# A change to a kernel

A Trainium2 kernel in raw Bass. Each change is traced through the code before it is run; then its result is given, and at the end why.

## The inputs

From the reference program:

~~~python
kernel_name = 'mk_adaln_d1_jaxref_r8_7c14a1'
~~~

The reference program's inputs, by name, type and shape:

~~~text
L0_attn_x: float32 [8, 512, 128]
L0_attn_A: float32 [64, 64]
L0_attn_Bw: float32 [64, 128]
L0_attn_Bb: float32 [64]
L0_attn_Cw: float32 [128, 64]
L0_attn_Cb: float32 [128]
L0_attn_Dw: float32 [128, 128]
L0_attn_Db: float32 [128]
L0_attn_W_ih: float32 [384, 128]
L0_attn_b_ih: float32 [384]
L0_attn_W_hh: float32 [384, 128]
L0_attn_b_hh: float32 [384]
L0_attn_proj_w: float32 [128, 128]
L0_attn_proj_b: float32 [128]
L0_attn_gate_w: float32 [2, 128]
L0_attn_gate_b: float32 [2]
L0_ffn_gate_w: float32 [8, 128]
L0_ffn_w1: float32 [8, 128, 512]
L0_ffn_b1: float32 [8, 512]
L0_ffn_w2: float32 [8, 512, 128]
L0_ffn_b2: float32 [8, 128]
L0_c: float32 [8, 128]
L0_wmod: float32 [128, 768]
~~~

## The kernel

This version passes the check below. Parts that the changes do not touch are left out, as marked.

~~~python
import concourse.bass as bass
from concourse import mybir
from contextlib import ExitStack
F32 = mybir.dt.float32
BF16 = mybir.dt.bfloat16
I32 = mybir.dt.int32
U32 = mybir.dt.uint32
ALU = mybir.AluOpType
ACT = mybir.ActivationFunctionType
AX = mybir.AxisListType
P = 128
B = 8
T = 16
NT = 32
SSM = 64
E = 8
FC = 4
EPS = 1e-5
BANK = 512
# ... lines 20 to 35 left out
SIZE = [6, 6, 6, 6, 5, 3]
NG = len(SIZE)
FIRST = [sum(SIZE[:k]) for k in range(NG)]
GMAX = max(SIZE)
# ... lines 40 to 46 stand in the diff
BUSY_EARLY = (3, 4, 5, 6, 7, 9, 10, 14, 15)
BUSY_LATE = (1, 2, 3, 4, 5, 6, 7, 8, 9, 10, 14, 15)
LATE = 26
def group_of_tile(j):
    return max(k for k in range(NG) if FIRST[k] <= j)
def group_of_slot(n):
# ... lines 53 to 71 stand in the diff
        todo = []
        for n in range(SLOT0[k], SLOT0[k + 1]):
            todo += [("A", n), ("B", n - 1) if n > SLOT0[k] else None, ("C", n), ("D", n)]
        todo.append(("B", SLOT0[k + 1] - 1))
        u += 1
        for what in todo:
            while u < NT * T and u % T not in (BUSY_EARLY if u < LATE * T else BUSY_LATE):
# ... lines 79 to 83 left out
            if kind == "D" and n + 1 < SLOT0[k + 1]:
                x_at[u] = n + 1
            if kind == "C" and n > SLOT0[k]:
                y_at[u] = n - 1
            u += 1
        y_at[u] = SLOT0[k + 1] - 1
    return pair_at, x_at, y_at
PAIR_AT, X_AT, Y_AT = schedule()
Y_STEP = {n: u for u, n in Y_AT.items()}
def final_steps():
    gather, final, u, f = {}, {}, 0, 0
    for k in range(NG):
        done = Y_STEP[SLOT0[k + 1] - 1]
# ... lines 97 to 103 stand in the diff
            f = max(f + 1, u + (4 if u < NT * T else 8 if k < NG - 1 else 3))
            final[FIRST[k] + i] = f
    return gather, final
GATHER_AT, FINAL_AT = final_steps()
U_END = max(FINAL_AT.values()) + 4
def adaln_kernel(nc, x, silu_in, weights, ssm_weights, w1, b1, w2, b2, col_bias, bias_a, bias_b,
                 bias_const, const, out):
    ctx = ExitStack()
    with ctx:
        def sb(name, shape, dt=F32):
            return ctx.enter_context(nc.sbuf_tensor(name, shape, dt))
        def bank(name):
            return ctx.enter_context(nc.psum_tensor(name, [P, 512], F32))
        def sem(name):
            return ctx.enter_context(nc.semaphore(name))
        x_sb = sb("x_sb", [P, NT * P])
# ... lines 120 to 137 left out
        ones_bf = sb("ones_bf", [P, P], BF16)
# ... lines 139 to 145 left out
        zeros = sb("zeros", [P, BANK])
# ... lines 147 to 170 left out
        h2_ring = sb("h2_ring", [P, RING, P])
# ... lines 172 to 179 left out
        prob = sb("prob", [P, NT])
        score = sb("score", [P, E])
        top = sb("top", [P, 1])
        order_i = sb("order_i", [P, P], I32)
# ... lines 184 to 205 stand in the diff
        y_sb = sb("y_sb", [P, NBUF, P])
        yg = sb("yg", [P, 4, P])
        fin_g = sb("fin_g", [P, P])
        o_sb = sb("o_sb", [P, 2, P])
        nr_bank = [bank("nr_bank0"), bank("nr_bank1")]
        zs_bank = bank("zs_bank")
# ... lines 212 to 219 stand in the diff
        bias_step, ones_set, ws_cleared = sem("bias_step"), sem("ones_set"), sem("ws_cleared")
        ct_sig_done, ct_done, ct_ready = sem("ct_sig_done"), sem("ct_done"), sem("ct_ready")
        mod_filled, mod_copied, mod_step, mod_ready = (
            sem("mod_filled"), sem("mod_copied"), sem("mod_step"), sem("mod_ready"))
        s_ready, bank_filled, w_all_loaded = sem("s_ready"), sem("bank_filled"), sem("w_all_loaded")
        state_zeroed, zeros_set, ring_cleared = sem("state_zeroed"), sem("zeros_set"), sem("ring_cleared")
        h_hist_ready, s_hist_ready = sem("h_hist_ready"), sem("s_hist_ready")
        r_ready, z_ready, rn_ready, s_fac_ready = sem("r_ready"), sem("z_ready"), sem("rn_ready"), sem("s_fac_ready")
        sig_ready = sem("sig_ready")
        r_seeded, n_seeded, zs_seeded, seed_step = sem("r_seeded"), sem("n_seeded"), sem("zs_seeded"), sem("seed_step")
        pre_n_ready, hs_ready, tanh_ready, h_ready = (
            sem("pre_n_ready"), sem("hs_ready"), sem("tanh_ready"), sem("h_ready"))
        ve1_done, ve2_done, rs1_ready, rs2_ready = sem("ve1_done"), sem("ve2_done"), sem("rs1_ready"), sem("rs2_ready")
        ln1_step, h1_ready = sem("ln1_step"), sem("h1_ready")
        h1T_filled, h1T_ready = sem("h1T_filled"), sem("h1T_ready")
        y_filled, gates_ready, yr_ready, mix_ready = (
            sem("y_filled"), sem("gates_ready"), sem("yr_ready"), sem("mix_ready"))
        mixg_done, x1_ready, ln2_step = sem("mixg_done"), sem("x1_ready"), sem("ln2_step")
        h2_ready, h2T_filled, h2T_ready = sem("h2_ready"), sem("h2T_filled"), sem("h2T_ready")
        logits_filled, lmax_done, ld_ready, sp_ready = (
# ... lines 240 to 248 stand in the diff
        x_filled, xT_ready = sem("x_filled"), sem("xT_ready")
        w1a_ready, w1b_ready, relu_a_ready, relu_b_ready = (
            sem("w1a_ready"), sem("w1b_ready"), sem("relu_a_ready"), sem("relu_b_ready"))
        w2_done, y_ready, fin_step, o_ready, stored = (
            sem("w2_done"), sem("y_ready"), sem("fin_step"), sem("o_ready"),
            [sem("stored0"), sem("stored1")])
        def ge(eng, s, n):
            if n > 0:
                eng.wait_ge(s, n)
        def exists(tile):
            return 0 <= tile < NT
        def steps(step):
            for u in range(U_END):
                step(u, u // T, u // T % 2, u % T)
        def below(n, b, m):
            return len(range(b, n, m)) if n > b else 0
# ... lines 265 to 270 left out
        def z_cols(g, width=B):
            at = 2 * P + g % (2 * T) * B
            return zs_bank[:, at:min(at + width, 4 * P)]
        def s_cols(g, rows=P, width=B):
            at = g % (2 * T) * B
            return zs_bank[0:rows, at:at + width]
        def zs_tile(c):
            at = c % 2 * P
# ... lines 279 to 284 left out
        def _(eng):
# ... lines 286 to 295 left out
            eng.dma_start(bc_sb[:, :], bias_const[:, :]).then_inc(bias_loaded, 16)
            eng.dma_start(x_sb[:, 2 * P:], x[:, 2 * P:]).then_inc(x_loaded, 16)
            for part, at, n in ((w1, 0, FC * P), (w2, FC * P, FC * P), (b1, 2 * FC * P, FC), (b2, 2 * FC * P + FC, P)):
# ... lines 299 to 332 stand in the diff
                at = rows_at(k)
                if n >= NBUF:
# ... lines 335 to 343 stand in the diff
                    store_y(Y_AT[u - 1])
                for j in range(NT):
                    if u == FINAL_AT[j] + 3:
# ... lines 347 to 349 left out
            for q in range(2):
                eng.wait_ge(stored[q], 16 * NT // 2)
        @block.gpsimd
        def _(eng):
            eng.memset(zeros[:, :], 0.0).then_inc(zeros_set, 1)
# ... lines 355 to 359 left out
            eng.memset(z_fac[:, :, :, 0], 0.0).then_inc(state_zeroed, 1)
            eng.memset(z_fac[:, :, :, 1], -1.0).then_inc(state_zeroed, 1)
            eng.memset(s_ring[:, 1, T - 1, :], 0.0).then_inc(state_zeroed, 1)
# ... lines 363 to 368 stand in the diff
                ge(eng, ready, j)
                nc.gpsimd.tensor_tensor(ve[:, :], mv[:, 1:2], eps[:, :], ALU.add).then_inc(ve_done, 1)
                ge(eng, ve_done, j + 1)
# ... lines 372 to 405 stand in the diff
        def _(eng):
            eng.dma_start(w_sb[:, W_MOD:], weights[:, W_MOD:]).then_inc(m_loaded, 16)
            eng.wait_ge(zeros_set, 1)
            def clear(ring, first, end, width):
                nc.scalar.copy(ring[:, 1, first:end, :], zeros[:, 0:width].unsqueeze(1).to_broadcast(
                    [P, end - first, width])).then_inc(ring_cleared, 1)
# ... lines 412 to 414 left out
            clear(h_ring, 8, T - 1, 3 * HW)
            clear(s_ring, 0, 8, S_WIDE)
            for k in range(2):
                if k == 1:
                    clear(s_ring, 8, T - 1, S_WIDE)
# ... lines 420 to 422 left out
            def pre_transposed(j, q):
                ge(eng, h1T_filled, j + 1)
                nc.scalar.copy(h1T[:, q, :], work[:, 0:P]).then_inc(h1T_ready, 1)
# ... lines 426 to 434 left out
            def step(g, c, q, t):
# ... lines 436 to 481 left out
                if exists(j):
# ... lines 483 to 488 left out
                    if t == 9:
                        ge(eng, h2T_filled, j + 1)
                        nc.scalar.copy(h2T[:, 1 - q, :], work[:, 0:P]).then_inc(h2T_ready, 1)
# ... lines 492 to 499 left out
        def _(eng):
            nc.vector.memset(h_ring[:, 1, T - 1, :], 0.0).then_inc(state_zeroed, 1)
            nc.vector.memset(h_ring[:, 0, :, :], 0.0).then_inc(state_zeroed, 1)
            eng.wait_ge(ct_sig_done, 1)
            nc.vector.tensor_tensor(ct_sig[:, :], ct_sig[:, :], ct_sb[:, :], ALU.mult).then_inc(ct_done, 1)
            eng.wait_ge(ct_done, 1)
            nc.vector.tensor_copy(ct_tok[:, :].rearrange("p (t b) -> p t b", b=B),
                                  ct_sig[:, :].unsqueeze(1).to_broadcast([P, T, B])).then_inc(ct_ready, 1)
            def layer_norm(j, st, mv, rs, xc, scale, shift, out, step, rs_ready, ready, part):
# ... lines 509 to 514 left out
                if part == 2:
                    ge(eng, step, 3 * j + 2)
                    nc.vector.scalar_tensor_tensor(out=xc[:, :], in0=xs, scalar=mv[:, 0:1], in1=scale,
                                                   op0=ALU.subtract, op1=ALU.mult).then_inc(step, 1)
                if part == 3:
                    ge(eng, step, 3 * j + 3)
                    ge(eng, rs_ready, j + 1)
                    nc.vector.scalar_tensor_tensor(out=out, in0=xc[:, :], scalar=rs[:, 0:1], in1=shift,
                                                   op0=ALU.mult, op1=ALU.add).then_inc(ready, 1)
            def pre(j, part):
                if part == 3:
                    ge(eng, h1T_filled, j)
                layer_norm(j, st1, mv1, rs1, xc1, mod_ca, mod_sa, h1[:, :], ln1_step, rs1_ready, h1_ready, part)
# ... lines 528 to 534 stand in the diff
            for part in range(2):
                pre(0, part)
            eng.wait_ge(s_loaded, 32)
            eng.wait_ge(zeros_set, 1)
            nc.vector.tensor_tensor(gate_bias[:, :], cb_sb[:, CB_IH:CB_IH + 3], cb_sb[:, CB_HH:CB_HH + 3],
                                    ALU.add).then_inc(seed_step, 1)
            eng.wait_ge(seed_step, 1)
            nc.vector.tensor_scalar(r_seed[:, :], zeros[:, 0:P], gate_bias[:, 0:1], None, ALU.add).then_inc(seed_step, 1)
            seed_n = n_seed[:, :].rearrange("p (c k) -> p c k", k=2)
            for g in range(2):
                nc.vector.tensor_scalar(zs_seed[:, g * P:(g + 1) * P], zeros[:, 0:P], gate_bias[:, 2 - g:3 - g], None,
                                        ALU.add).then_inc(seed_step, 1)
                nc.vector.tensor_scalar(seed_n[:, :, g], zeros[:, 0:P], cb_sb[:, CB_N + g:CB_N + g + 1], None,
                                        ALU.add).then_inc(seed_step, 1)
            eng.wait_ge(seed_step, SEED_STEPS)
            eng.wait_ge(mod_copied, 1)
            nc.vector.tensor_scalar(mod_ca, mod_ca, 1.0, None, ALU.add).then_inc(mod_step, 1)
# ... lines 552 to 563 left out
            nc.vector.tensor_scalar(mod_cb, mod_cb, 1.0, None, ALU.add).then_inc(mod_step, 1)
            nc.vector.tensor_scalar(ms, gates, 0.0, 2.0, ALU.is_ge, ALU.mult).then_inc(mod_step, 1)
            nc.vector.scalar_tensor_tensor(out=ma, in0=gates, scalar=-1.0, in1=gates,
                                           op0=ALU.mult, op1=ALU.max).then_inc(mod_step, 1)
# ... lines 568 to 570 left out
            nc.vector.scalar_tensor_tensor(out=gates, in0=ms, scalar=-1.0, in1=ma,
                                           op0=ALU.add, op1=ALU.mult).then_inc(mod_ready, 1)
# ... lines 573 to 575 left out
            def bias_part(n):
# ... lines 577 to 585 left out
                if what == 1 and k == 0:
                    nc.vector.tensor_scalar(bias_bf[:, :], part_b[:, :], mask, None, ALU.mult).then_inc(bias_step, 1)
                if what == 1 and k > 0:
                    nc.vector.scalar_tensor_tensor(out=bias_bf[:, :], in0=part_b[:, :], scalar=mask,
                                                   in1=bias_bf[:, :], op0=ALU.mult, op1=ALU.add).then_inc(bias_step, 1)
                if what == 2:
                    nc.vector.tensor_tensor(part_f[:, :], part_f[:, :], part_b[:, :],
                                            ALU.subtract).then_inc(bias_step, 1)
            def route(j, jq, t):
                if t == 10:
                    ge(eng, logits_filled, j + 1)
                    nc.vector.reduce_max(lmax[:, :], work[:, 0:E], AX.X).then_inc(lmax_done, 1)
                if t == 11:
                    ge(eng, lmax_done, j + 1)
                    nc.vector.tensor_scalar(ld[:, :], work[:, 0:E], lmax[:, 0:1], None,
                                            ALU.subtract).then_inc(ld_ready, 1)
                    ge(eng, ld_ready, j + 1)
                    nc.vector.scalar_tensor_tensor(out=score[:, :], in0=ld[:, :], scalar=0.0,
                                                   in1=const_sb[:, C_SCORE:C_SCORE + E],
                                                   op0=ALU.is_ge, op1=ALU.mult).then_inc(route_step, 1)
                if t == 12:
                    ge(eng, route_step, 5 * j + 1)
                    nc.vector.reduce_max(top[:, :], score[:, :], AX.X).then_inc(route_step, 1)
# ... lines 609 to 611 left out
                    nc.vector.tensor_tensor(ex[:, :], sp[:, :], rn[:, :], ALU.mult).then_inc(route_step, 1)
                if t == 13:
                    ge(eng, route_step, 5 * j + 5)
                    nc.vector.reciprocal(prob[:, j:j + 1], esum[:, :]).then_inc(prob_done, 1)
                    nc.vector.tensor_scalar(onehot[:, j, :], score[:, :], top[:, 0:1], None,
                                            ALU.is_equal).then_inc(onehot_ready, 1)
            def route_sum(j):
                ge(eng, route_step, 5 * j + 4)
# ... lines 620 to 675 stand in the diff
                if g == 0:
                    eng.wait_ge(mod_ready, 1)
                if g == T:
                    eng.wait_ge(x_loaded, 16)
                    eng.wait_ge(ring_cleared, 4)
                pq, pt = (q, t - 1) if t else (1 - q, T - 1)
                k = t % 2
                if exists(c):
                    ge(eng, rn_ready, 2 * g + 2)
                    pairs = nr_bank[q][:, 2 * t * B:2 * (t + 1) * B]
                    nc.vector.tensor_tensor_scan(pairs, r_fac[:, k, :, :].rearrange("p b k -> p (b k)"), pairs,
                                                 0.0, ALU.mult, ALU.add).then_inc(pre_n_ready, 1)
                if 0 < g <= NT * T:
                    ge(eng, s_fac_ready, g)
                    nc.vector.tensor_tensor(s_ring[0:SSM, pq, pt, 0:B], s_fac[0:SSM, 0, :], s_fac[0:SSM, 1, :],
                                            ALU.mult).then_inc(hs_ready, 1)
# ... lines 692 to 698 left out
                if g in Y_AT:
# ... lines 700 to 702 left out
                    nc.vector.tensor_tensor(y_sb[:, n % NBUF, :], y_bank[:, 0:P], bx2[:, n % NBUF, :],
                                            ALU.add).then_inc(y_ready, 1)
                if exists(c):
                    ge(eng, tanh_ready, g + 1)
                    nc.vector.tensor_tensor_scan(h_ring[:, q, t, 0:3 * B],
                                                 z_fac[:, k, :, :].rearrange("p b m -> p (b m)"),
                                                 nhn[:, k, :, :].rearrange("p b m -> p (b m)"),
                                                 0.0, ALU.mult, ALU.add).then_inc(h_ready, 1)
                    ge(eng, h_ready, g + 1)
# ... lines 712 to 716 left out
                if PAIR_AT.get(g, " ")[0] in "AC":
                    kind, n = PAIR_AT[g]
                    h = kind == "C"
                    ge(eng, w1b_ready, 2 * n + h + 1)
# ... lines 721 to 732 stand in the diff
                    if t == 0:
                        pre(c + 1, 0)
                        pre(c + 1, 1)
# ... lines 736 to 738 left out
                if exists(j):
                    xs = x_sb[:, j * P:(j + 1) * P]
                    if t == 4:
                        ge(eng, yr_ready, j + 1)
                        nc.vector.scalar_tensor_tensor(out=mix[:, :], in0=work[:, Y_S:Y_S + P],
                                                       scalar=g_sb[:, 0:1], in1=yr_sb[:, :],
                                                       op0=ALU.mult, op1=ALU.add).then_inc(mix_ready, 1)
                        ge(eng, mix_ready, j + 1)
                        nc.vector.tensor_tensor(mixg[:, :], mix[:, :], mod_ga, ALU.mult).then_inc(mixg_done, 1)
                    if t == 5:
                        ge(eng, mixg_done, j + 1)
                        nc.vector.tensor_tensor(xs, mixg[:, :], xs, ALU.add).then_inc(x1_ready, 1)
# ... lines 751 to 754 left out
                for j in range(NT):
                    if g == FINAL_AT[j]:
                        eng.wait_ge(yg_loaded[j % 4], 16 * (j // 4 + 1))
                        ge(eng, o_ready, j)
                        nc.vector.scalar_tensor_tensor(out=fin_g[:, :], in0=yg[:, j % 4, :], scalar=prob[:, j:j + 1],
                                                       in1=mod_gb, op0=ALU.mult, op1=ALU.mult).then_inc(fin_step, 1)
                        ge(eng, fin_step, j + 1)
                        ge(eng, stored[j % 2], 16 * (j // 2))
                        nc.vector.tensor_tensor(o_sb[:, j % 2, :], fin_g[:, :], x_sb[:, j * P:(j + 1) * P],
                                                ALU.add).then_inc(o_ready, 1)
            steps(step)
        @block.tensor
        def _(eng):
            mm = nc.tensor.matmul
            eng.wait_ge(zeros_set, 1)
            for filled in (nr_bank[0], nr_bank[1], zs_bank):
                last = mm(filled[:, :], zeros[:, 0:P], zeros[:, :], start=True, stop=True)
            last.then_inc(bank_filled, 1)
            eng.wait_ge(ct_ready, 1)
            eng.wait_ge(m_loaded, 16)
# ... lines 775 to 780 stand in the diff
                    nc.tensor.transpose(work[:, 0:P], h1[:, :], ident).then_inc(h1T_filled, 1)
                if part == 1:
                    ge(eng, n_seeded, 2 * j + 2)
                    ge(eng, h1T_ready, j + 1)
                    mm(n_pairs(q, 0, P)[:, :, 1], w_sb[:, W_IH + 2 * P:W_IH + 3 * P], h1T[:, q, :],
                       start=False, stop=True, skip_group_check=True)
                if part == 2:
                    ge(eng, r_seeded, j + 1)
                    mm(r_cols(q, 0, P), w_sb[:, W_IH:W_IH + P], h1T[:, q, :],
                       start=False, stop=True, skip_group_check=True)
                if part in (3, 4):
# ... lines 792 to 794 left out
                    mm(zs_tile(q)[:, g, :], w_sb[:, w:w + P], h1T[:, q, :], start=False, stop=True,
                       skip_group_check=True)
# ... lines 797 to 802 left out
            def state_space(g, pq, pt):
                return mm(s_cols(g, width=S_WIDE), ws_sb[:, 0:P], s_ring[:, pq, pt, :],
                          start=False, stop=True, skip_group_check=True)
            def hold_clock(u, width):
                ge(eng, xT_ready, sum(at < u for at in X_AT))
                mm(x_bank[:, 0:width], ident, w_sb[:, W_MOD:W_MOD + width], start=True, stop=True)
# ... lines 809 to 819 stand in the diff
                    b = n % NBUF
                    if kind in "AC":
                        h = kind == "C"
                        if not h:
                            eng.wait_ge(wx_loaded[b], 16 * (n // NBUF + 1))
                            ge(eng, xT_ready, n + 1)
                        at = 2 * h * P
                        ge(eng, relu_a_ready, 2 * n + h)
                        mm(hid_bank[0][:, 0:P], wx1[:, b, at:at + P], xT[:, n % 2, :],
                           start=True, stop=True).then_inc(w1a_ready, 1)
                        ge(eng, relu_b_ready, 2 * n + h)
                        mm(hid_bank[1][:, 0:P], wx1[:, b, at + P:at + 2 * P], xT[:, n % 2, :],
                           start=True, stop=True).then_inc(w1b_ready, 1)
                    else:
                        h = kind == "B"
                        at = 2 * h * P
# ... lines 836 to 842 left out
            def step(g, c, q, t):
# ... lines 844 to 848 left out
                if exists(c):
                    ge(eng, h_ready, g)
                    h = h_of(pq, pt, HW)
                    mm(r_cols(q, t, R_WIDE), w_sb[:, W_HH:W_HH + P], h[:, 0:R_WIDE],
                       start=False, stop=True, skip_group_check=True).then_inc(r_ready, 1)
                    if t == 4 and exists(c + 1):
                        ge(eng, r_seeded, c + 2)
                    mm(n_pairs(q, t, N_WIDE)[:, :, 0], w_sb[:, W_HH + 2 * P:W_HH + 3 * P], h[:, 0:N_WIDE],
                       start=False, stop=True, skip_group_check=True).then_inc(rn_ready, 1)
                    ge(eng, s_fac_ready, g)
                    z = z_cols(g, Z_WIDE)
                    mm(z, w_sb[:, W_HH + P:W_HH + 2 * P], h[:, 0:z.shape[1]],
                       start=False, stop=True, skip_group_check=True).then_inc(z_ready, 1)
                    if g not in PAIR_AT:
                        hold_clock(g, P if c > 0 and t in (0, 1, 2, 9, 10, 11, 12, 13) else 2 * P)
                j = c - 1
                if exists(j):
# ... lines 866 to 872 stand in the diff
                    if t == 1:
                        ge(eng, h_hist_ready, c)
                        mm(work[:, Y_R:Y_R + P], h_hist[:, :], w_sb[:, W_PROJ:W_PROJ + P],
                           start=False, stop=False)
                    if t == 2:
                        ge(eng, s_hist_ready, c)
                        mm(work[:, Y_S:Y_S + P], s_hist[:, :], ws_sb[:, P:2 * P],
                           start=False, stop=True).then_inc(y_filled, 1)
                    if t == 9:
                        ge(eng, h2_ready, j + 1)
                        if exists(c + 1):
                            ge(eng, h1T_ready, c + 2)
                        nc.tensor.transpose(work[:, 0:P], h2_ring[:, j % RING, :], ident).then_inc(h2T_filled, 1)
                    if t == 10:
                        ge(eng, h2T_ready, j + 1)
                        mm(work[:, 0:E], h2T[:, jq, :], w_sb[:, W_ROUTE:W_ROUTE + E],
                           start=True, stop=True).then_inc(logits_filled, 1)
                if exists(c + 1):
                    if t == 7:
# ... lines 892 to 913 stand in the diff
                if exists(c):
                    if t == 5 and exists(c + 1):
# ... lines 916 to 918 left out
                    if exists(c + 1) and t in (12, 13):
                        pre(c + 1, 1 - q, t - 9)
                    state_space(g, pq, pt).then_inc(s_ready, 1)
                if exists(c + 1) and t == 11:
# ... lines 923 to 925 left out
def kernel(**inputs):
# ... lines 927 to 931 left out
    def zeros(*shape):
# ... lines 933 to 946 left out
    def rows(*parts):
# ... lines 948 to 968 left out
~~~

## The check

Each version is built for the chip and then run in the instruction-level simulator with its race detector on. The run must end, and the outputs must be finite and agree with the reference within bounds. A version can fail by a data race, a semaphore race, a deadlock, NaN or inf, wrong values, a read of memory that it has not written, or a refusal by the build. The simulator fills memory that was never written with NaN and refuses most reads of bytes that still belong to an earlier tile.

## Change 1, to the kernel above

~~~diff
--- before.py
+++ after.py
@@ -40,7 +40,9 @@
 SMAX = GMAX + E - 1
 SLOT0 = [sum(SIZE[:k]) + k * (E - 1) for k in range(NG + 1)]
 NSLOT = SLOT0[NG]
-DISPATCH_STEPS = 11
+DISPATCH_STEPS = 10
+PLACE_STEPS = 5
+BLOCKS = -(-(E * GMAX + E - 1) // FC) * FC
 NBUF = 4
 RING = 12
 W_EXP = 2 * FC * P + FC + P
@@ -53,19 +55,22 @@
     return max(k for k in range(NG) if SLOT0[k] <= n)
 def last_tile(k):
     return FIRST[k] + SIZE[k] - 1
-def place_at(k, n):
+def place_at(j, n):
+    if n < 2:
+        return (j + 2) * T - 1
+    return (j + 2) * T + (n - 2 if j + 2 < NT else 0)
+def dispatch_at(k, n):
     at = (last_tile(k) + 2) * T
-    return at + (n if at < NT * T else n // 3)
-def scatter_at(k, i):
-    at = (last_tile(k) + 2) * T
-    return at + (9 + 2 * i if at < NT * T else 3 + i)
+    return at + (2 + n if at < NT * T else 1 + n // 3)
+def scatter_at(j):
+    return (j + 2) * T + (4 if j + 2 < NT else 0)
 def rows_at(k):
-    return scatter_at(k, SIZE[k] - 1) + 1
+    return dispatch_at(k, DISPATCH_STEPS - 1) + 1
 def schedule():
     pair_at, x_at, y_at = {}, {}, {}
     u = 0
     for k in range(NG):
-        u = max(u, rows_at(k) + 3)
+        u = max(u, rows_at(k) + 4)
         while u < NT * T and u % T not in BUSY_LATE:
             u += 1
         x_at[u] = SLOT0[k]
@@ -97,7 +102,7 @@
         for i in range(SIZE[k]):
             u = max(u + 1, done + (4 if k < NG - 1 else 1))
             if u < NT * T:
-                u += (5 - u) % T
+                u += (5 - u) % (T if k < 2 else T // 2)
             elif k < NG - 1:
                 u += 1
             gather[FIRST[k] + i] = u
@@ -184,22 +189,26 @@
         before = sb("before", [P, P], BF16)
         count_i = sb("count_i", [P, 16], I32)
         count = sb("count", [P, 16])
-        count_rows = sb("count_rows", [P, GMAX])
+        block_i = sb("block_i", [P, E * GMAX], I32)
+        block_row = sb("block_row", [P, E, GMAX])
         ones_e = sb("ones_e", [P, E])
         onehot = sb("onehot", [P, NT, E], BF16)
-        rank = sb("rank", [P, GMAX + 1, E])
+        row = sb("row", [P, E])
+        row_own = sb("row_own", [P, E])
+        next_row = sb("next_row", [P, NT, E])
         over = sb("over", [P, E, GMAX])
         n_slots = sb("n_slots", [P, E])
         end_slot = sb("end_slot", [P, E])
-        first_slot = sb("first_slot", [P, E])
-        row = sb("row", [P, GMAX, E])
-        row_own = sb("row_own", [P, GMAX, E])
-        pos_f = sb("pos_f", [P, GMAX])
+        pos_f = sb("pos_f", [P, 1])
         pos = sb("pos", [P, NT], U32)
         passed = sb("passed", [P, SMAX, E])
+        ended = sb("ended", [P, SMAX, E])
         expert_f = sb("expert_f", [P, SMAX])
+        first_f = sb("first_f", [P, SMAX])
+        block_f = sb("block_f", [P, SMAX])
         expert = sb("expert", [P, NG, SMAX], I32)
-        xs_sb = sb("xs_sb", [P, 2, SMAX, P])
+        place = sb("place", [P, NG, SMAX], I32)
+        xs_sb = sb("xs_sb", [P, NBUF, P])
         xT = sb("xT", [P, 2, P])
         hid_a = sb("hid_a", [P, 2, P])
         hid_b = sb("hid_b", [P, 2, P])
@@ -212,8 +221,7 @@
         hid_bank = [bank("hid_bank_a"), bank("hid_bank_b")]
         y_bank, x_bank = bank("y_bank"), bank("x_bank")
         work = bank("work")
-        hs = [nc.dram_tensor(f"hs{g}", (SMAX * P, P), F32) for g in range(2)]
-        ys = [nc.dram_tensor(f"ys{g}", (SMAX * P, P), F32) for g in range(2)]
+        rows = [nc.dram_tensor(f"rows{g}", (BLOCKS * P, P), F32) for g in range(3)]
         c_loaded, s_loaded, m_loaded = sem("c_loaded"), sem("s_loaded"), sem("m_loaded")
         x0_loaded, w_loaded, x_loaded = sem("x0_loaded"), sem("w_loaded"), sem("x_loaded")
         bias_loaded = sem("bias_loaded")
@@ -240,9 +248,9 @@
             sem("logits_filled"), sem("lmax_done"), sem("ld_ready"), sem("sp_ready"))
         route_step, prob_done, onehot_ready = sem("route_step"), sem("prob_done"), sem("onehot_ready")
         iota_set, tables_set = sem("iota_set"), sem("tables_set")
-        rank_filled, rank_read, dispatch = sem("rank_filled"), sem("rank_read"), sem("dispatch")
-        hs_zeroed = sem("hs_zeroed")
-        scattered, xs_loaded = [sem("scattered0"), sem("scattered1")], [sem("xs_loaded0"), sem("xs_loaded1")]
+        rank_filled, placed, dispatch = sem("rank_filled"), sem("placed"), sem("dispatch")
+        rows_zeroed = [sem(f"rows_zeroed{g}") for g in range(3)]
+        scattered, xs_loaded = [sem(f"scattered{g}") for g in range(3)], [sem(f"xs_loaded{b}") for b in range(NBUF)]
         wx_loaded = [sem(f"wx_loaded{b}") for b in range(NBUF)]
         y_stored = [sem(f"y_stored{b}") for b in range(NBUF)]
         yg_loaded = [sem(f"yg_loaded{b}") for b in range(4)]
@@ -299,34 +307,32 @@
                 eng.dma_start(w_all[:, :, at:at + n],
                               part[:, :].rearrange("p (e n) -> p e n", e=E)).then_inc(w_all_loaded, 16)
             eng.wait_ge(zeros_set, 1)
-            for g in range(2):
-                eng.dma_start(hs[g].ap().rearrange("(s p) d -> p s d", p=P),
-                              zeros[:, 0:P].unsqueeze(1).to_broadcast([P, SMAX, P])).then_inc(hs_zeroed, 16)
-            def load_rows(k):
-                g = k % 2
-                eng.wait_ge(scattered[g], 16 * sum(SIZE[i] for i in range(g, k + 1, 2)))
-                if k >= 2:
-                    ge(eng, x_filled, SLOT0[k - 1])
-                s = SIZE[k] + E - 1
-                eng.dma_start(xs_sb[:, g, 0:s, :],
-                              hs[g].ap()[0:s * P, :].rearrange("(s p) d -> p s d", p=P)).then_inc(xs_loaded[g], 16)
+            def zero_rows(g):
+                eng.dma_start(rows[g].ap().rearrange("(p s r) d -> p s (r d)", p=P, r=FC),
+                              zeros[:, :].unsqueeze(1).to_broadcast([P, BLOCKS // FC, BANK])
+                              ).then_inc(rows_zeroed[g], 16)
+            def blocks(k):
+                return rows[k % 3].ap().rearrange("(s p) d -> p s d", p=P)
+            zero_rows(0)
             def load_expert(n):
                 k, b = group_of_slot(n), n % NBUF
+                s = n - SLOT0[k]
                 ge(eng, y_ready, n - NBUF + 1)
                 eng.wait_ge(dispatch, DISPATCH_STEPS * (k + 1))
-                s = n - SLOT0[k]
-                e = eng.value_load(expert[0:1, k, s:s + 1], min_val=0, max_val=E - 1)
                 if n == 0:
                     eng.wait_ge(w_all_loaded, 64)
+                e = eng.value_load(expert[0:1, k, s:s + 1], min_val=0, max_val=E - 1)
                 eng.dma_start(wx[:, b:b + 1, :], w_all[:, bass.ds(e, 1), :]).then_inc(wx_loaded[b], 16)
+                if s == 0:
+                    eng.wait_ge(scattered[k % 3], 16 * sum(SIZE[i] for i in range(k % 3, k + 1, 3)))
+                at = eng.value_load(place[0:1, k, s:s + 1], min_val=0, max_val=BLOCKS - 1)
+                eng.dma_start(xs_sb[:, b:b + 1, :], blocks(k)[:, bass.ds(at, 1), :]).then_inc(xs_loaded[b], 16)
             def store_y(n):
                 k, b = group_of_slot(n), n % NBUF
-                if n == SLOT0[k] and k >= 2:
-                    for i in range(4):
-                        ge(eng, yg_loaded[i], 16 * below(FIRST[k - 1], i, 4))
+                s = n - SLOT0[k]
                 ge(eng, y_ready, n + 1)
-                s = n - SLOT0[k]
-                eng.dma_start(ys[k % 2].ap()[s * P:(s + 1) * P, :], y_sb[:, b, :]).then_inc(y_stored[b], 16)
+                at = eng.value_load(place[0:1, k, s:s + 1], min_val=0, max_val=BLOCKS - 1)
+                eng.dma_start(blocks(k)[:, bass.ds(at, 1), :], y_sb[:, b:b + 1, :]).then_inc(y_stored[b], 16)
             load_at = {}
             for n in range(NSLOT):
                 k = group_of_slot(n)
@@ -335,9 +341,9 @@
                     at = max(at, Y_STEP[n - NBUF] + 1)
                 load_at.setdefault(at, []).append(n)
             def step(u, c, q, t):
-                for k in range(NG):
-                    if u == rows_at(k):
-                        load_rows(k)
+                if t == 0 and c in (2, 6):
+                    ge(eng, h_ready, u)
+                    zero_rows(1 if c == 2 else 2)
                 for n in load_at.get(u, []):
                     load_expert(n)
                 if u - 1 in Y_AT:
@@ -363,6 +369,7 @@
             eng.memset(s_ring[:, 0, :, :], 0.0).then_inc(state_zeroed, 1)
             nc.gpsimd.iota(order_i[:, :], [[1, P]], base=0, channel_multiplier=-1).then_inc(iota_set, 1)
             nc.gpsimd.iota(count_i[:, :], [[1, 16]], base=0, channel_multiplier=0).then_inc(iota_set, 1)
+            nc.gpsimd.iota(block_i[:, :], [[P, E * GMAX]], base=0, channel_multiplier=0).then_inc(iota_set, 1)
             eng.wait_ge(zeros_set, 3)
             def rstd(j, mv, ve, rs, step, ve_done, ready):
                 ge(eng, step, 3 * j + 2)
@@ -372,34 +379,35 @@
                 nc.gpsimd.tensor_tensor(rs[:, :], ve[:, :], half[:, :], ALU.pow).then_inc(ready, 1)
             def index(tensor, j):
                 return bass.IndirectOffsetOnAxis(ap=tensor[:, j:j + 1], axis=0)
-            def scatter(k, i):
-                if k == 0 and i == 0:
-                    eng.wait_ge(hs_zeroed, 32)
-                if i == 0:
-                    ge(eng, xs_loaded[k % 2], 16 * (k // 2))
-                    eng.wait_ge(dispatch, DISPATCH_STEPS * k + 8)
-                j = FIRST[k] + i
-                nc.gpsimd.indirect_dma_start(hs[k % 2].ap(), index(pos, j),
-                                             h2_ring[:, j % RING, :], None).then_inc(scattered[k % 2], 16)
+            def scatter(j):
+                k = group_of_tile(j)
+                if j == FIRST[k]:
+                    eng.wait_ge(rows_zeroed[k % 3], 16)
+                    if k >= 3:
+                        for b in range(4):
+                            ge(eng, yg_loaded[b], 16 * below(FIRST[k - 2], b, 4))
+                eng.wait_ge(placed, PLACE_STEPS * (j + 1))
+                nc.gpsimd.indirect_dma_start(rows[k % 3].ap(), index(pos, j),
+                                             h2_ring[:, j % RING, :], None).then_inc(scattered[k % 3], 16)
             def gather(j):
                 k = group_of_tile(j)
                 for b in range(NBUF):
                     ge(eng, y_stored[b], 16 * below(SLOT0[k + 1], b, NBUF))
                 ge(eng, o_ready, j - 3)
                 nc.gpsimd.indirect_dma_start(yg[:, j % 4, :], None,
-                                             ys[k % 2].ap(), index(pos, j)).then_inc(yg_loaded[j % 4], 16)
+                                             rows[k % 3].ap(), index(pos, j)).then_inc(yg_loaded[j % 4], 16)
             rstd(0, mv1, ve1, rs1, ln1_step, ve1_done, rs1_ready)
             def step(u, c, q, t):
                 if t == 0 and exists(c + 1):
                     rstd(c + 1, mv1, ve1, rs1, ln1_step, ve1_done, rs1_ready)
                 if t == 6 and exists(c - 1):
                     rstd(c - 1, mv2, ve2, rs2, ln2_step, ve2_done, rs2_ready)
-                for k in range(NG):
-                    for i in range(SIZE[k]):
-                        if u == scatter_at(k, i):
-                            scatter(k, i)
                 for j in range(NT):
+                    if u == scatter_at(j):
+                        ge(eng, h_ready, min(u, NT * T))
+                        scatter(j)
                     if u == GATHER_AT[j]:
+                        ge(eng, h_ready, min(u, NT * T))
                         gather(j)
             steps(step)
         @block.scalar
@@ -528,7 +536,7 @@
             def post(j, part):
                 if part == 3 and j >= RING:
                     k = group_of_tile(j - RING)
-                    ge(eng, scattered[k % 2], 16 * sum(SIZE[i] for i in range(k % 2, k + 1, 2)))
+                    ge(eng, scattered[k % 3], 16 * sum(SIZE[i] for i in range(k % 3, k + 1, 3)))
                 layer_norm(j, st2, mv2, rs2, xc2, mod_cb, mod_sb, h2_ring[:, j % RING, :], ln2_step, rs2_ready, h2_ready,
                            part)
             eng.wait_ge(x0_loaded, 16)
@@ -620,56 +628,63 @@
                 nc.vector.reduce_sum(esum[:, :], ex[:, :], AX.X).then_inc(route_step, 1)
             def tables(n):
                 if n == 0:
-                    eng.wait_ge(iota_set, 2)
+                    eng.wait_ge(iota_set, 3)
                     nc.vector.tensor_scalar(before[:, :], order_i[:, :], 0.0, None, ALU.is_gt).then_inc(tables_set, 1)
+                if n == 1:
                     nc.vector.tensor_copy(count[:, :], count_i[:, :]).then_inc(tables_set, 1)
-                if n == 1:
-                    eng.wait_ge(tables_set, 3)
-                    nc.vector.tensor_scalar(count_rows[:, :], count[:, 0:GMAX], 128.0, None,
-                                            ALU.mult).then_inc(tables_set, 1)
+                    nc.vector.tensor_copy(block_row[:, :, :].rearrange("p e i -> p (e i)"),
+                                          block_i[:, :]).then_inc(tables_set, 1)
                 if n == 2:
                     eng.wait_ge(tables_set, 4)
-            def read_rank(k):
-                n = SIZE[k] + 1
-                ge(eng, rank_filled, k + 1)
-                ge(eng, dispatch, DISPATCH_STEPS * k)
-                nc.vector.tensor_copy(rank[:, 0:n, :], work[:, 0:n * E].rearrange("p (i e) -> p i e", e=E)
-                                      ).then_inc(rank_read, 1)
-            def place(k, n):
-                m, s, j = SIZE[k], SIZE[k] + E - 1, FIRST[k]
-                ge(eng, rank_read, k + 1)
+            def place_rows(j, n):
+                done = PLACE_STEPS * j
+                before_j = block_row[:, :, 0] if j in FIRST else next_row[:, j - 1, :]
+                if n == 0:
+                    ge(eng, rank_filled, j + 1)
+                    ge(eng, placed, done)
+                    nc.vector.tensor_tensor(row[:, :], before_j, work[:, 0:E], ALU.add).then_inc(placed, 1)
+                if n == 1:
+                    nc.vector.tensor_tensor(next_row[:, j, :], before_j, work[:, E:2 * E], ALU.add).then_inc(placed, 1)
+                if n == 2:
+                    ge(eng, placed, done + 2)
+                    nc.vector.tensor_tensor(row_own[:, :], row[:, :], onehot[:, j, :], ALU.mult).then_inc(placed, 1)
+                if n == 3:
+                    ge(eng, placed, done + 3)
+                    nc.vector.reduce_sum(pos_f[:, :], row_own[:, :], AX.X).then_inc(placed, 1)
+                if n == 4:
+                    ge(eng, placed, done + 4)
+                    nc.vector.tensor_copy(pos[:, j:j + 1], pos_f[:, :]).then_inc(placed, 1)
+            def lay_out(k, n):
+                m, s = SIZE[k], SIZE[k] + E - 1
+                ge(eng, placed, PLACE_STEPS * (last_tile(k) + 1))
                 ge(eng, dispatch, DISPATCH_STEPS * k + n)
                 if n == 0:
-                    nc.vector.tensor_tensor(over[:, :, 0:m], rank[:, m, :].unsqueeze(2).to_broadcast([P, E, m]),
-                                            count_rows[:, 0:m].unsqueeze(1).to_broadcast([P, E, m]),
-                                            ALU.is_gt).then_inc(dispatch, 1)
+                    nc.vector.tensor_tensor(over[:, :, 0:m],
+                                            next_row[:, last_tile(k), :].unsqueeze(2).to_broadcast([P, E, m]),
+                                            block_row[:, :, 0:m], ALU.is_gt).then_inc(dispatch, 1)
                 if n == 1:
                     nc.vector.reduce_sum(n_slots[:, :], over[:, :, 0:m], AX.X).then_inc(dispatch, 1)
                 if n == 2:
                     nc.vector.tensor_tensor_scan(end_slot[:, :], ones_e[:, :], n_slots[:, :], 0.0,
                                                  ALU.mult, ALU.add).then_inc(dispatch, 1)
+                ends = end_slot[:, :].unsqueeze(1).to_broadcast([P, s, E])
                 if n == 3:
-                    nc.vector.tensor_tensor(first_slot[:, :], end_slot[:, :], n_slots[:, :],
-                                            ALU.subtract).then_inc(dispatch, 1)
+                    nc.vector.tensor_tensor(passed[:, 0:s, :], ends, count[:, 0:s].unsqueeze(2).to_broadcast([P, s, E]),
+                                            ALU.is_le).then_inc(dispatch, 1)
                 if n == 4:
-                    nc.vector.scalar_tensor_tensor(out=row[:, 0:m, :],
-                                                   in0=first_slot[:, :].unsqueeze(1).to_broadcast([P, m, E]),
-                                                   scalar=128.0, in1=rank[:, 0:m, :],
-                                                   op0=ALU.mult, op1=ALU.add).then_inc(dispatch, 1)
+                    nc.vector.reduce_sum(expert_f[:, 0:s], passed[:, 0:s, :], AX.X).then_inc(dispatch, 1)
                 if n == 5:
-                    nc.vector.tensor_tensor(row_own[:, 0:m, :], row[:, 0:m, :], onehot[:, j:j + m, :],
-                                            ALU.mult).then_inc(dispatch, 1)
+                    nc.vector.tensor_tensor(ended[:, 0:s, :], passed[:, 0:s, :], ends, ALU.mult).then_inc(dispatch, 1)
                 if n == 6:
-                    nc.vector.reduce_sum(pos_f[:, 0:m], row_own[:, 0:m, :], AX.X).then_inc(dispatch, 1)
+                    nc.vector.reduce_max(first_f[:, 0:s], ended[:, 0:s, :], AX.X).then_inc(dispatch, 1)
                 if n == 7:
-                    nc.vector.tensor_copy(pos[:, j:j + m], pos_f[:, 0:m]).then_inc(dispatch, 1)
+                    nc.vector.scalar_tensor_tensor(out=block_f[:, 0:s], in0=expert_f[:, 0:s], scalar=float(GMAX),
+                                                   in1=first_f[:, 0:s], op0=ALU.mult,
+                                                   op1=ALU.subtract).then_inc(dispatch, 1)
                 if n == 8:
-                    nc.vector.tensor_tensor(passed[:, 0:s, :], end_slot[:, :].unsqueeze(1).to_broadcast([P, s, E]),
-                                            count[:, 0:s].unsqueeze(2).to_broadcast([P, s, E]),
-                                            ALU.is_le).then_inc(dispatch, 1)
+                    nc.vector.tensor_tensor(place[:, k, 0:s], block_f[:, 0:s], count[:, 0:s],
+                                            ALU.add).then_inc(dispatch, 1)
                 if n == 9:
-                    nc.vector.reduce_sum(expert_f[:, 0:s], passed[:, 0:s, :], AX.X).then_inc(dispatch, 1)
-                if n == 10:
                     nc.vector.tensor_scalar(expert[:, k, 0:s], expert_f[:, 0:s], float(E - 1), None,
                                             ALU.min).then_inc(dispatch, 1)
             def step(g, c, q, t):
@@ -721,12 +736,14 @@
                     nc.vector.tensor_scalar(hid_b[:, h, :], hid_bank[1][:, 0:P],
                                             bx1[:, n % NBUF, 2 * h + 1:2 * h + 2], 0.0,
                                             ALU.add, ALU.max).then_inc(relu_b_ready, 1)
+                for i in range(NT):
+                    for n in range(PLACE_STEPS):
+                        if g == place_at(i, n):
+                            place_rows(i, n)
                 for i in range(NG):
-                    if g == (last_tile(i) + 2) * T - 1:
-                        read_rank(i)
                     for n in range(DISPATCH_STEPS):
-                        if g == place_at(i, n):
-                            place(i, n)
+                        if g == dispatch_at(i, n):
+                            lay_out(i, n)
                 if exists(c - 1) and 10 <= t <= 13:
                     route(c - 1, 1 - q, t)
                 if exists(c + 1):
@@ -775,6 +792,8 @@
             for k in range(2):
                 mm(nr_bank[k][:, 0:3 * P], ct_tok[:, :], w_sb[:, W_MOD + k * 3 * P:W_MOD + (k + 1) * 3 * P],
                    start=False, stop=True, skip_group_check=True).then_inc(mod_filled, 1)
+            for _ in range(2):
+                mm(x_bank[:, :], zeros[:, 0:P], zeros[:, :], start=True, stop=True)
             def pre(j, q, part):
                 if part == 0:
                     ge(eng, h1_ready, j + 1)
@@ -809,11 +828,9 @@
             def experts(u):
                 if u in X_AT:
                     n = X_AT[u]
-                    k = group_of_slot(n)
-                    if n == SLOT0[k]:
-                        eng.wait_ge(xs_loaded[k % 2], 16 * (k // 2 + 1))
+                    eng.wait_ge(xs_loaded[n % NBUF], 16 * (n // NBUF + 1))
                     ge(eng, xT_ready, n)
-                    nc.tensor.transpose(x_bank[:, 0:P], xs_sb[:, k % 2, n - SLOT0[k], :],
+                    nc.tensor.transpose(x_bank[:, 0:P], xs_sb[:, n % NBUF, :],
                                         ident).then_inc(x_filled, 1)
                 if u in PAIR_AT:
                     kind, n = PAIR_AT[u]
@@ -866,7 +883,7 @@
                     jq = 1 - q
                     if t == 0:
                         ge(eng, ld_ready, j)
-                        ge(eng, rank_read, sum(last_tile(k) + 2 <= c for k in range(NG)))
+                        ge(eng, placed, PLACE_STEPS * (j - 1) + 2)
                         mm(work[:, 0:2 * P + 2], ones_tok, bias_bf[:, :],
                            start=True, stop=False)
                         mm(work[:, 0:P + 2], h1T[:, jq, :], w_sb[:, W_DG:W_DG + P + 2], start=False, stop=False)
@@ -892,22 +909,14 @@
                         ge(eng, mix_ready, c)
                         pre(c + 1, 1 - q, 0)
                 experts(g)
-                for k in range(NG):
-                    if g == (last_tile(k) + 1) * T + 14:
-                        j, m = FIRST[k], SIZE[k]
-                        ge(eng, onehot_ready, j + m)
-                        if k == 0:
-                            eng.wait_ge(tables_set, 4)
-                        mm(work[:, 0:m * E], before[:, :], onehot[:, j:j + m, :].rearrange("p i e -> p (i e)"),
-                           start=True, stop=False, skip_group_check=True)
-                        for i in range(m):
-                            for first, end in [(1, m), (m, m + 1)] if i == 0 else [(i + 1, m + 1)]:
-                                if end > first:
-                                    later = work[:, first * E:end * E].rearrange("p (i e) -> p i e", e=E)
-                                    last = mm(later, ones_bf[:, :],
-                                              onehot[:, j + i, :].unsqueeze(1).to_broadcast([P, end - first, E]),
-                                              start=False, stop=i == m - 1, skip_group_check=True)
-                        last.then_inc(rank_filled, 1)
+                if exists(c - 1) and t == 14:
+                    j = c - 1
+                    ge(eng, onehot_ready, c)
+                    if c == 1:
+                        eng.wait_ge(tables_set, 4)
+                    mm(work[:, 0:E], before[:, :], onehot[:, j, :], start=True, stop=True, skip_group_check=True)
+                    mm(work[:, E:2 * E], ones_bf[:, :], onehot[:, j, :],
+                       start=False, stop=True, skip_group_check=True).then_inc(rank_filled, 1)
                 if exists(c + 1) and t == 8:
                     ge(eng, rn_ready, 2 * g + 2)
                     pre(c + 1, 1 - q, 1)
~~~

### Trace

1. Hunks in order.
 - Constants: `DISPATCH_STEPS` 11→10, `PLACE_STEPS=5`, `BLOCKS=-(-(48+7)//4)*4=56`.
 - Step maps: `place_at`, `dispatch_at`, `scatter_at`, `rows_at`, a start offset of +4, gather spacing T//2 for k≥2.
 - SBUF: `block_i`, `block_row`, `next_row`, `ended`, `first_f`, `block_f`, `place`; `xs_sb` shrinks to NBUF slots.
 - DRAM: `hs`/`ys` become three `rows` tensors.
 - Semaphores: `placed`, `rows_zeroed[3]`, `scattered[3]`, `xs_loaded[4]`.
 - Sync: `zero_rows`, in-place load and store by `place`.
 - Pool: third iota, per-tile scatter, `h_ready` waits.
 - Vector: `post` wait, `tables`, `place_rows`, `lay_out`.
 - Tensor: two x_bank matmuls, per-slot `xs_loaded`, the `placed` wait, a per-tile rank in `work`.

2. Zeroing. `"(p s r) d -> p s (r d)"` with p=128, r=4 gives s=14=BLOCKS//FC and rows of 512=BANK, matching `zeros` broadcast. Every byte of 7168 rows is covered. `rows[0]` is issued at the start, `rows[1]` at step 32, `rows[2]` at 96; first scatters are at tiles 0 (36), 6 (132), 12 (228), each behind `rows_zeroed[k % 3]` ≥16.

3. Row arithmetic. `block_i` holds 128·i for i<48, so `block_row[:, e, 0]`=768e. Tile j adds its exclusive rank from `work[:, 0:E]`; `next_row` adds the totals in `work[:, E:2E]`. Summing against `onehot` gives 768e plus the rank in the group, at most 6143, exact in fp32. `over` counts i<m with 768e+count>768e+128i, which is ceil(count/128).

4. Slot arithmetic. For slot n, `expert_f` counts ended experts and `first_f` is the greatest end among them, zero if none. `place`=6e−first+n, the right block. For unused slots e=8: 48−total+n; n≤m+6 and total≥m give at most 54, below `max_val` 55. Those blocks are distinct and zeroed, and the expert index is clamped to 7. Values agree with the earlier mapping.

5. Rank in PSUM. Is the second matmul safe with start=False? The Trainium skill's PSUM page says the start matmul clears written bits over the whole bank in its quadrants, and a later one overwrites where the bit is clear. Columns 8–15 are clear, so they are overwritten. `rank_filled` rides on the second matmul. The write at t=14 follows `onehot_ready`, itself behind `route_step` 5j+5, so `ld` has already read `work`.

6. Next overwrite of `work`. At t=0 the tensor waits `placed` ≥ 5(j−1)+2. Both vector reads of tile j−1 run at `place_at`=(j+1)T−1, one step before g=cT. For c=2: ≥2, from step 31. For c=32: ≥152, from step 511. For tile 31 the rank is at 526 and the reads at 527. Reads and writes of the bank are separated; no cycle.

7. `placed` chain. n=0 waits 5j, n=2 waits 5j+2, then +3, +4. `before_j` is `next_row[j-1]`, covered by 5j. `lay_out` waits 5(last+1) and is traced after `place_rows` in the same step (group 0: step 114 for both). Each `dispatch` wait is 10k+n; expert and place are the last two, and Sync waits 10(k+1).

8. Tables. Vector gives `before`, `count`, `block_row`, three increments; the old code also had three and the same final 4, so one comes from a left-out line. The iota wait is 3 with three iotas. The first need has moved from step 110 to step 30. The calls of `tables` are not printed; were they after step 30, tensor and vector would block. No printed line shows that, so it stays an open risk.

9. Can a scatter wait on a later gather in the same Pool queue? Group 0: `rows_at`=124, x at 129, pairs from 131, nine per 16 steps. With 52 entries the last is at 218 and Y at 219 (223 if the `None` costs a step; that line is left out). Gathers: 229, 245, 261, 277, 293, 309. The scatter of tile 18 at 324 needs tiles <6. It closes in either case.

10. Group 1: x at 225, Y at 315 or 319, gathers 325…405; the scatter of tile 24 at 420 needs tiles <12. Group 2: x at 321, Y at 411 or 415, gathers 421, 429, …, 461; the scatter of tile 29 at 500 needs tiles <18. There tile 18's gather (493) shares `yg_loaded[2]`, but it waited `o_ready` 15, hence tile 14's final, which waited 64. No mixed count.

11. Tail. Group 3 gathers: 493, 501, 509, 517, 519, 521, before the scatter of tile 31 at 528. Tile 23's gather needs `o_ready` 20, vector step 505. Group 5: dispatch ends at 532, loads not before 533. Pool's `h_ready` waits are capped at 512, the total available, and ask only for earlier vector steps.

12. Removed waits. The `x_filled` guard on `xs_sb` is replaced by `ge(eng, y_ready, n - NBUF + 1)`: slot n−4's y implies its transpose. The old `ys` reuse guard is replaced by `yg_loaded` in `scatter`; those gathers waited every `y_stored`. Loads of group k+3 follow through `scattered[k % 3]`.

13. In-place store. Does `store_y(n)` overwrite a block before its load finishes? `y_ready` n+1 follows the experts' matmuls, which follow `xs_loaded[n % NBUF]`. Other slots use other blocks. The DMA page says transfers on one queue are unordered; here the semaphore chain orders the one true overlap. Load n+4 and store n overlap in time on different blocks, clean if real addresses are compared.

14. `h2_ring` reuse. Tile 12 waits `scattered[0]` 96, whose last scatter issues at 116. Tile 30 needs 192 there, last at 404, before c=31. No circular wait.

15. The x_bank matmuls are 512 fp32 wide, one bank, reading `zeros` already waited for, and precede any reader. Eight banks remain, semaphores grow by about five, and `xs_sb` shrinks by 11 KiB. Vector operands start at partition 0 with at most one PSUM input.

16. Weighing. No printed line yields a fault. The riskiest new access is the in-place block store, closed by `eng.wait_ge(xs_loaded[n % NBUF], 16 * (n // NBUF + 1))` behind `y_ready`. What remains is the unprinted time of `tables` and how dynamic DRAM slices are compared. The forecast is a pass.

Verdict before the run: it passes the check (chance of passing: 77 in 100).

### Result

The version passed the check.

## Why change 1 passed

A near version deadlocked:

~~~text
DeadlockException: Deadlock detected!
simulate(): machine quiescent with 39 timeline(s) still parked — deadlock:
  core 0 I-16447: parked on SemWait { wait: SyncWait { sync_type: semaphore, id: 141, ant_name: Some("rs2_ready"), wait_mode: sem_ge_imm, wait_value: Some(31), wait_reg: None }, receive_overhead_ns: 7 }
  core 0 I-23525: parked on SemWait { wait: SyncWait { sync_type: semaphore, id: 137, ant_name: Some("h_ready"), wait_mode: sem_ge_imm, wait_value: Some(505), wait_reg: None }, receive_overhead_ns: 29 }
[cut]
~~~

From that version to this one:

~~~diff
--- before.py
+++ after.py
@@ -103,5 +103,5 @@
             u = max(u + 1, done + (4 if k < NG - 1 else 1))
             if u < NT * T:
-                u += (5 - u) % T
+                u += (5 - u) % (T if k < 2 else T // 2)
             elif k < NG - 1:
                 u += 1
~~~

The easiest break is Pool's in-order queue. At `FIRST` tiles of groups 3 to 5, `scatter` waits for older gathers through `ge(eng, yg_loaded[b], 16 * below(FIRST[k - 2], b, 4))`. Those gathers are issued by the same queue, so each must come earlier in it.

The case that the two versions decide differently is tile 29. Its scatter is at step 500 and needs the gathers of tiles 0 to 17, so `yg_loaded[1]` must reach 80. With `u += (5 - u) % (T if k < 2 else T // 2)`, group 2 gathers at 421, 429, 437, 445, 453 and 461.

In the near version, `u += (5 - u) % T` gives 421, 437, 453, 469, 485 and 501. Tile 17's gather then stands behind the scatter that waits for it, and `yg_loaded[1]` stops at 64. Pool never reaches step 502, where `rstd(30, ...)` would raise `rs2_ready` to 31. The message shows a wait on exactly that value. The wait for `h_ready` 505 is likely a follower of the stalled recurrence. The printed part of the message does not show Pool's own wait.

The deciding rule comes from the code: a queue must not wait for an instruction that it issues later. The Trainium skill's PSUM page describes the GpSimd queue as strict FIFO.

On a chip. No chip run of this version is shown, and a pass in the simulator leaves that open.

The trace in hindsight. The forecast was right. Step 10 decided it: it put tile 17's gather at 461, before the scatter of tile 29 at 500. Step 9 asked the right question and closed 309 against 324, and step 10 also closed 405 against 420. In the passing version these two margins, 15 steps each, are narrower than the 39 steps of tile 29.

Step 4 is false where it says "Those blocks are distinct and zeroed". Each `rows` tensor is zeroed once and reused by group k+3, so in groups 3 to 5 the unused slots' blocks can hold earlier stored rows. These are finite and never gathered.

Step 8 rested on left-out calls of `tables`, and step 9 on whether `None` costs a step; both values of Y give the same gathers. The pass settles the `tables` doubt and the comparison of dynamic DRAM slices for the simulator only.

To carry over. When a change makes one queue's scatter wait for gathers issued on that same queue, compute both step tables for every reused buffer and check that the last gather awaited is issued before the scatter.
